# A change to a kernel

A Trainium2 kernel in raw Bass. Each change is traced through the code before it is run; then its result is given, and at the end why.

## The inputs

The reference program's inputs, by name, type and shape:

~~~text
L0_attn_x: float32 [2, 2048, 256]
L0_attn_Wqkv: float32 [768, 256]
L0_attn_Wproj: float32 [256, 256]
L0_attn_bproj: float32 [256]
L0_ffn_gate_w: float32 [8, 256]
L0_ffn_w1: float32 [8, 256, 256]
L0_ffn_w3: float32 [8, 256, 256]
L0_ffn_w2: float32 [8, 256, 256]
L1_attn_Wq: float32 [256, 256]
L1_attn_Wk: float32 [256, 256]
L1_attn_Wv: float32 [256, 256]
L1_attn_Wo: float32 [256, 256]
L1_ffn_centroid: float32 [8, 256]
L1_ffn_Wg: float32 [8, 256, 684]
L1_ffn_bg: float32 [8, 684]
L1_ffn_W1: float32 [8, 256, 684]
L1_ffn_b1: float32 [8, 684]
L1_ffn_W2: float32 [8, 684, 256]
L1_ffn_b2: float32 [8, 256]
~~~

## The kernel

This version passes the check below. Parts that the changes do not touch are left out, as marked.

~~~python
from contextlib import ExitStack
import concourse.bass as bass
from concourse import mybir
ALU = mybir.AluOpType
ACT = mybir.ActivationFunctionType
AX = mybir.AxisListType
F32 = mybir.dt.float32
BF16 = mybir.dt.bfloat16
F16 = mybir.dt.float16
I32 = mybir.dt.int32
U32 = mybir.dt.uint32
P = 128
T, C = 4096, 256
KC = C // P
NT = T // P
NB = 2
TB = NT // NB
TS = T // NB
H, D = 16, 16
E = 8
# ... lines 21 to 24 left out
NTILE = 2 * T // P + E - 1
# ... lines 26 to 28 left out
GR = 4
HR = 64
# ... lines 31 to 37 left out
NBC = 2
ds = bass.ds
class Serial:
    def __init__(self, eng, sem):
        self.eng, self.sem, self.n = eng, sem, 0
    def __call__(self, ins):
        ins.then_inc(self.sem, 1)
        self.n += 1
        self.eng.wait_ge(self.sem, self.n)
class Stage:
# ... lines 48 to 59 left out
    def sb(self, name, shape, dt=F32, side="left"):
        return self.stack.enter_context(self.nc.sbuf_tensor(f"{self.name}_{name}", shape, dt, side=side))
    def ps(self, name, shape, dt=F32):
        return self.stack.enter_context(self.nc.psum_tensor(f"{self.name}_{name}", shape, dt))
    def sem(self, name):
        self.held.append(self.nc.alloc_semaphore(f"{self.name}_{name}"))
        return self.held[-1]
    def sems(self, name, n):
        return [self.sem(f"{name}{i}") for i in range(n)]
class Step:
# ... lines 70 to 79 left out
    def again(self, eng, sem, value):
        if not isinstance(value, int) or value > 0:
            eng.wait_ge(sem, value)
# ... lines 83 to 95 left out
def constants(nc, st, k):
# ... lines 97 to 105 left out
    with Stage(nc, "cst") as s:
# ... lines 107 to 109 left out
        filled, picked, turned = s.sem("filled"), s.sem("picked"), s.sem("turned")
# ... lines 111 to 132 left out
            def _(dve):
                dve.wait_ge(filled, 6)
                dve.tensor_copy(k.lane[:, :], tmp[:, :]).then_inc(turned, 1)
                dve.tensor_copy(k.odd_rows[:, :], todd[:, :]).then_inc(turned, 1)
                dve.tensor_copy(k.lane1[:, :], tcol[:, :]).then_inc(turned, 1)
                dve.tensor_copy(k.onesb[:, :], k.ones[:, :]).then_inc(turned, 1)
                dve.wait_ge(picked, 3)
                dve.tensor_copy(k.identh[:, :], k.ident[:, :]).then_inc(turned, 1)
def transpose_squares(nc, k, name, squares, small, stream):
    N = len(squares)
    with Stage(nc, name) as s:
# ... lines 144 to 148 left out
        loaded = s.sems("loaded", N)
        sm_loaded = s.sem("sm_loaded")
        turned, sm_turned = s.sem("turned"), s.sem("smt")
        def out_of(n):
            return ps[:, n, :].rearrange("p (k c) -> p k c", k=KC)
        with nc.Block() as block:
            @block.sync
            def _(sp):
                for n, (src, _) in enumerate(squares):
                    sp.dma_start(raw[:, n, :, :], src.rearrange("(b p) c -> p b c", p=P)).then_inc(loaded[n], 16)
                for j, (src, _) in enumerate(small):
                    sp.dma_start(rawsm[:, j, :], src).then_inc(sm_loaded, 16)
                load_stream(sp)
            @block.tensor
            def _(pe):
                for n in range(N):
                    pe.wait_ge(loaded[n], 16)
                    for kk in range(KC):
                        for b in range(KC):
                            mm = pe.transpose(ps[:, n, kk * C + b * P:kk * C + (b + 1) * P],
                                              raw[:, n, b, kk * P:(kk + 1) * P], k.ident[:, :])
                    mm.then_inc(turned, 1)
                pe.wait_ge(sm_loaded, 16 * len(small))
                for j in range(len(small)):
                    for kk in range(KC):
                        mm = pe.transpose(pss[:, (j * KC + kk) * E:(j * KC + kk + 1) * E],
                                          rawsm[:, j, kk * P:(kk + 1) * P], k.ident[0:E, 0:E])
                mm.then_inc(sm_turned, 1)
            @block.vector
            def _(dve):
                stream_sums(dve)
            @block.scalar
            def _(act):
                for n, (_, dst) in enumerate(squares):
                    act.wait_ge(turned, n + 1)
                    act.activation(dst, out_of(n), ACT.Copy)
                act.wait_ge(sm_turned, 1)
                for j, (_, dst) in enumerate(small):
                    act.activation(dst, pss[:, j * KC * E:(j + 1) * KC * E].rearrange("p (k e) -> p k e", k=KC),
                                   ACT.Copy)
def tile(ap, t):
    return ap[:, ds(t, 1), :].rearrange("p a c -> p (a c)")
class Norm:
    def __init__(self, s, k):
        self.k, self.std = k, s.sb("std", [P, NT])
        self.merged, self.rooted, self.inverted = s.sem("merged"), s.sem("rooted_var"), s.sem("inverted_std")
# ... lines 195 to 209 left out
def stream_loads(nc, k, s, x, bproj):
    G = 4
    in_, b_in = s.sems("xin", NT // G), s.sem("bin")
    def sync(sp):
        xd = x.rearrange("b (p t) c -> p b t c", p=P)
        for g in range(NT // G):
            bb, t0 = g * G // TB, g * G % TB
            sp.dma_start(k.x[:, g * G:(g + 1) * G, :], xd[:, bb, t0:t0 + G, :]).then_inc(in_[g], 16)
# ... lines 218 to 225 left out
def linear_attention_in(nc, k):
    CH = BANK
    TC = CH // P
    NCH = T // CH
    SCH = NCH // NB
    with Stage(nc, "lai") as s:
# ... lines 232 to 236 left out
        kx = s.sb("kx", [P, NB, KC, C + 1])
        kxT = s.sb("kxT", [P, KC, NB * KC, P])
# ... lines 239 to 243 left out
        (start, normed, x_turned, x_out, projected, clipped, raised, phi_ready, kx_added, kx_saved, kx_turned,
         kx_out, kv_ready) = (
            s.sem(v) for v in ("start", "normed", "xturned", "xout", "projected", "clipped", "raised", "phi", "kxadded",
# ... lines 247 to 249 left out
        with nc.Block() as block:
            @block.sync
            def _(sp):
                for src, slot in k.expert_squares:
                    sp.dma_start(slot, src.rearrange("(b p) c -> p b c", p=P)).then_inc(k.experts_in, 16)
            @block.gpsimd
            def _(pool):
                pool.memset(xn[:, :, :, C:C + 1], 1.0).then_inc(start, 1)
            @block.vector
            def _(dve):
# ... lines 260 to 302 left out
                dve.tensor_tensor(k.kvd[:, :, :, 0:P].rearrange("p b k c -> p (b k) c"),
                                  psQ[:, 0, :].rearrange("p (n c) -> p n c", c=P),
                                  k.blockdiag[:, :].unsqueeze(1).to_broadcast([P, NB * KC, P]), ALU.mult)
            @block.scalar
            def _(act):
                norm.scalar(act)
                for c in range(NCH + 1):
                    if c < NCH:
                        for kk in range(KC):
                            act.wait_ge(x_turned, c * 2 + kk + 1)
                            if c >= 2:
                                act.wait_ge(projected, (c - 1) * 4)
                            act.activation(xnT[:, c % 2, kk, :], psT[:, kk, :], ACT.Copy).then_inc(x_out, 1)
                    if c:
                        for u in range(4):
                            act.wait_ge(clipped, (c - 1) * 4 + u + 1)
                            act.activation(low[:, u, :], low[:, u, :], ACT.Exp).then_inc(raised, 1)
                for cc in range(KC):
                    act.wait_ge(kx_turned, 1)
                    act.activation(kxT[:, cc, :, :].rearrange("p n c -> p (n c)"), psT[:, cc, :],
                                   ACT.Copy).then_inc(kx_out, 1)
            @block.tensor
            def _(pe):
                pe.wait_ge(start, 1)
                def turn(c):
                    pe.wait_ge(normed, (c + 1) * TC)
                    for kk in range(KC):
# ... lines 330 to 334 left out
                        mm.then_inc(x_turned, 1)
# ... lines 336 to 370 left out
                for cc in range(KC):
                    for n in range(NB * KC):
# ... lines 373 to 376 left out
                for n in range(NB * KC):
# ... lines 378 to 383 left out
def linear_attention_out(nc, k):
    NPR = NT // 2
    HH = H // KC
    with Stage(nc, "lao") as s:
# ... lines 388 to 394 left out
        (biased, multiplied, guarded, inverted, divided, o_turned, o_out, y_ready, y_added) = (
            s.sem(v) for v in ("biased", "mult", "guarded", "inverted", "div", "oturned", "oout", "y", "yadd"))
        def sums(j):
            v = psN[:, j, :, 0:KC * (P + HH)].rearrange("p t (k c) -> p t k c", k=KC)
            return v[:, :, :, 0:P].rearrange("p t k (h d) -> p t k h d", d=D), v[:, :, :, P:P + HH]
        with nc.Block() as block:
            @block.gpsimd
            def _(pool):
                for n in range(NPR):
                    x = k.x[:, 2 * n:2 * n + 2, :]
                    pool.tensor_tensor(x, x, k.bproj[:, :].unsqueeze(1).to_broadcast([P, 2, C]),
                                       ALU.add).then_inc(biased, 1)
            @block.tensor
            def _(pe):
                for st in range(NPR + 2):
                    if st < NPR:
# ... lines 411 to 413 left out
                        for q in range(2):
                            t = 2 * n + q
                            for kk in range(KC):
                                mm = pe.matmul(psN[:, n % 2, q, kk * (P + HH):(kk + 1) * (P + HH)],
                                               k.qT[:, kk, t * P:(t + 1) * P], k.kvd[:, t // TB, kk, :],
# ... lines 419 to 441 left out
            def _(act):
                for n in range(NPR):
                    act.wait_ge(o_turned, n + 1)
                    if n >= 2:
                        act.wait_ge(y_ready, n - 1)
                    act.activation(oT[:, n % 2, :, :, :].rearrange("p k q c -> p (k q c)"), psT[:, n % 2, :],
                                   ACT.Copy).then_inc(o_out, 1)
            @block.vector
            def _(dve):
                for st in range(NPR + 3):
                    if st < NPR:
                        n = st
                        num, d = sums(n % 2)
# ... lines 455 to 472 left out
                                          k.x[:, 2 * n:2 * n + 2, :], ALU.add).then_inc(y_added, 1)
                    if st >= 3:
                        n = st - 3
                        dve.wait_ge(y_added, n + 1)
# ... lines 477 to 482 stand in the diff
        xn = area[:, 0:R * C].rearrange("p (r c) -> p r c", c=C)
        xnT = area[:, R * C:(R + 8) * C].rearrange("p (r k c) -> p r k c", r=2, k=KC)
        LT = s.sb("LT", [P, P])
        gate = s.sb("gate", [P, KC, GW])
# ... lines 487 to 495 left out
        normed, turned, x_out, scored, scores_out, logits, csq_ready = (
            s.sem(v) for v in ("normed", "turned", "xout", "scored", "scoresout", "logits", "csq"))
        stored = s.sems("stored", R // G)
# ... lines 499 to 503 left out
        m1, m2, c1, row, row2 = (s.sb(v, [P, NT]) for v in ("m1", "m2", "c1", "row", "row2"))
        p12 = s.sb("p12", [P, NT, 2])
        w12 = s.sb("w12", [P, NT, 2])
        hi, lo, dstv = (s.sb(v, [P, NT, 2]) for v in ("hi", "lo", "dstv"))
# ... lines 508 to 522 left out
        raw, pad, big = (area[:, at + n * NTILE:at + (n + 1) * NTILE] for n in range(3))
        assert at + 3 * NTILE <= (R + 10) * C
        chain, soft, softed, sums_asked, sums_ready, matched, hot, weighted, tab_added = (
            s.sem(v) for v in ("chain", "soft", "softed", "asked", "sums", "matched", "hot", "weighted", "tabadd"))
        squares = k.expert_squares if layer == 0 else []
        gate_clear, gate_in = s.sem("gateclear"), s.sem("gatein")
        w_turned, w_out = s.sem("wturned"), s.sem("wout")
# ... lines 530 to 534 left out
        with nc.Block() as block:
            @block.sync
            def _(sp):
                for g in range(NT // G):
                    j = g % (R // G)
                    sp.wait_ge(normed, (g + 1) * G)
                    sp.dma_start(xn_d[:, g * G:(g + 1) * G, :], xn[:, j * G:(j + 1) * G, :]).then_inc(stored[j], 16)
                if meanwhile:
                    meanwhile(sp)
                for j in range(R // G):
                    sp.wait_ge(stored[j], 16 * (NT // R))
            @block.scalar
            def _(act):
# ... lines 548 to 563 left out
                if layer == 0:
# ... lines 565 to 585 left out
            def _(pool):
                pool.memset(gate[:, :, :], 0.0).then_inc(gate_clear, 1)
            @block.tensor
            def _(pe):
# ... lines 590 to 618 left out
                if layer == 1:
# ... lines 620 to 648 left out
            def _(dve):
# ... lines 650 to 660 left out
                ser(dve.tensor_scalar(desc[:, :], k.lane[:, 0:E], -1.0, float(E), ALU.mult, ALU.add))
                if layer == 1:
# ... lines 663 to 667 left out
                if layer == 0:
# ... lines 669 to 675 left out
                else:
                    ser(dve.tensor_tensor(xsq[:, :], k.rstd[:, :], k.rstd[:, :], ALU.mult))
                    ser(dve.scalar_tensor_tensor(xsq[:, :], xsq[:, :], float(C), k.mv[:, :, 1], ALU.mult, ALU.mult))
# ... lines 679 to 696 left out
                if layer == 0:
# ... lines 698 to 715 left out
                ser(dve.tensor_scalar(nf[:, :], incl[:, NT - 1, :], float(P - 1), None, ALU.add))
# ... lines 717 to 721 left out
                ser(dve.tensor_scalar(first[:, :], first[:, :], float(P), None, ALU.mult))
# ... lines 723 to 726 left out
                for j, one in enumerate((one1, one2)):
                    ser(dve.tensor_tensor(work[:, :, :], one[:, :, :], pos[:, :, :], ALU.mult))
                    ser(dve.tensor_reduce(dstv[:, :, j], work[:, :, :], AX.X, ALU.add))
                flat = dstv[:, :, :].rearrange("p t j -> p (t j)")
                ser(dve.tensor_copy(pi[:, :], flat))
                ser(dve.tensor_scalar(pj[:, :], pi[:, :], 7, None, ALU.logical_shift_right))
                ser(dve.tensor_copy(hi[:, :, :].rearrange("p t j -> p (t j)"), pj[:, :]))
                ser(dve.tensor_scalar(pj[:, :], pi[:, :], P - 1, None, ALU.bitwise_and))
# ... lines 735 to 741 stand in the diff
                    v = ap[:, n * PG // 2:(n + 1) * PG // 2, :].rearrange("p t j -> p (t j)")
                    return v.unsqueeze(2).to_broadcast([P, PG, width])
                def lanes(width):
                    return k.lane[:, 0:width].unsqueeze(1).to_broadcast([P, PG, width])
                for n in range(NPG):
# ... lines 747 to 749 left out
                    dve.tensor_tensor(hiEq[:, r, :, :], lanes(NTILE), wide(hi, n, NTILE),
                                      ALU.is_equal).then_inc(matched, 1)
                    dve.tensor_tensor(oneLo[:, r, :, :], lanes(P), wide(lo, n, P), ALU.is_equal)
                    dve.wait_ge(matched, n + 1)
                    dve.tensor_tensor(oneHi[:, r, :, 0, :], hiEq[:, r, :, :], wide(dstv, n, NTILE),
# ... lines 755 to 758 left out
                ser(dve.tensor_scalar(tes[:, :], tes[:, :], float(E - 1), None, ALU.min))
                ser(dve.tensor_copy(k.tile_expert[:, :], tes[0:1, :]))
                dve.wait_ge(tab_added, NPG)
                ser(dve.tensor_copy(k.wgt[:, :], psTab[:, NTILE:2 * NTILE]))
                ser(dve.tensor_copy(raw[:, :], psTab[:, 0:NTILE]))
# ... lines 764 to 775 stand in the diff
            t, g = at, at % GR
            if t >= GR:
                pool.wait_ge(got[g], t // GR * 16)
                pool.wait_ge(x_turned, t - GR + 1)
            pool.indirect_dma_start(xg[:, g, :], None, k.xn_d,
                                    bass.IndirectOffsetOnAxis(k.tok[:, t:t + 1].bitcast(U32), 0)).then_inc(got[g], 16)
        if at >= LAG:
# ... lines 783 to 791 stand in the diff
    with Stage(nc, "ex0") as s:
        xg = s.sb("xg", [P, GR, C])
        xT = s.sb("xT", [P, 2, KC, P])
        sg = s.sb("sg", [P, 2, F0])
# ... lines 796 to 802 left out
        (x_turned, x_out, h_ready, gated, h_done, h_turned, h_out, y_ready, y_done) = (
            s.sem(v) for v in ("xturned", "xout", "hready", "gated", "hdone", "hturned", "hout", "yready",
                               "ydone"))
        got, put = s.sems("got", GR), s.sems("put", 2)
        AR = 4
        piece = s.sb("piece", [P, AR, AC])
        piece_in, piece_seen = s.sems("piecein", AR), s.sem("pieceseen")
        BP = 96
        rows = s.sb("biasrows", [BP, NBC, E * F1 // BP])
        rows_in, cleared = s.sem("rowsin"), s.sem("cleared")
        assert NAC == NTILE + 1
        with nc.Block() as block:
            @block.sync
            def _(sp):
                flat = [w.rearrange("e c f -> (e c f)").rearrange("(p n) -> p n", p=P) for w in k.wgu_src]
                for n, w in enumerate(k.w1_src):
                    sp.dma_start(k.w1_raw[:, n, :, :], w.rearrange("(b p) c -> p b c", p=P)).then_inc(k.w1_in, 16)
                sp.dma_start(k.cent_raw[:, :], k.cent_src).then_inc(k.w1_in, 16)
                for n, b in enumerate(k.b_src):
                    sp.dma_start(rows[:, n, :], b.rearrange("e f -> (e f)").rearrange("(p n) -> p n", p=BP)).then_inc(rows_in, 16)
                for n in range(NAC):
                    if n >= AR:
                        sp.wait_ge(piece_seen, n - AR + 1)
                    m = n % (NAC // 3)
                    sp.dma_start(piece[:, n % AR, :], flat[n // (NAC // 3)][:, m * AC:(m + 1) * AC]).then_inc(
                        piece_in[n % AR], 16)
            @block.gpsimd
            def _(pool):
                slot_transfers(pool, k, xg, y, got, put, x_turned, y_done)
            @block.tensor
            def _(pe):
                for st in steps(pe, NTILE, 8, 3):
                    eh, ey = (pe.value_load(k.tile_expert[0:1, ds(st.tile(lag), 1)], min_val=0, max_val=E - 1)
                              if st.on(lag) else None for lag in (1, 3))
                    if st.on(0):
                        t, g, j = st.tile(0), st.slot(0, GR), st.slot(0, 2)
                        pe.wait_ge(got[g], st.lap(0, GR) * 16 + 16)
                        st.again(pe, x_out, t - 1)
                        for kk in range(KC):
                            mm = pe.transpose(psX[:, j, kk * P:(kk + 1) * P], xg[:, g, kk * P:(kk + 1) * P],
                                              k.ident[:, :])
                        mm.then_inc(x_turned, 1)
# ... lines 845 to 861 left out
                    if st.on(3):
                        t, j = st.tile(3), st.slot(3, 2)
                        pe.wait_ge(h_out, t + 1)
                        st.again(pe, y_done, t - 1)
# ... lines 866 to 871 left out
            def _(act):
                for st in steps(act, NTILE, 8, 2):
                    if st.on(0):
                        t, j = st.tile(0), st.slot(0, 2)
                        act.wait_ge(x_turned, t + 1)
# ... lines 877 to 891 left out
            def _(dve):
# ... lines 893 to 895 left out
                dve.tensor_reduce(k.amax[0:BP, NAC:NAC + NBC], rows[:, :, :], AX.X, ALU.max, apply_absolute_value=True)
                for st in steps(dve, NTILE, 4, 1):
# ... lines 898 to 906 left out
                    if st.on(1):
                        t, j = st.tile(1), st.slot(1, 2)
                        dve.wait_ge(y_ready, t + 1)
                        st.again(dve, put[j], st.lap(1, 2) * 16)
                        dve.tensor_scalar(y[:, j, :], psY[:, j, 0:C], k.wgt[:, ds(t, 1)], None,
                                          ALU.mult).then_inc(y_done, 1)
                a = (NAC - 1) % AR
# ... lines 914 to 950 stand in the diff
        junk = s.sb("junk", [P, 2, C])
        R = 4
        y = s.sb("y", [P, R, 2, 4, C])
        std = s.sb("std", [P, NT])
        got, paired, added, x_stored, merged, rooted_var, inverted = (
            s.sems("got", R), s.sem("paired"), s.sem("added"), s.sem("xstored"), s.sem("merged"), s.sem("rootedvar"),
            s.sem("inverted"))
        rows = k.y_d[0:2 * T, :].rearrange("(n p t) c -> p n t c", p=P, n=2)
        s2, y0, a, am, b, d, f = (s.sb(v, [P, NT]) for v in ("s2", "y0", "a", "am", "b", "d", "f"))
        normed, clipped, squared, chain, asked, rooted = (
            s.sem(v) for v in ("normed", "clipped", "squared", "chain", "asked", "rooted"))
        G = 4
        w1_turned = s.sem("w1turned")
# ... lines 964 to 966 left out
        topped, spread, scales_made = s.sem("topped"), s.sem("spread"), s.sem("scalesmade")
        with nc.Block() as block:
            @block.tensor
            def _(pe):
                pe.wait_ge(k.w1_in, 16 * 5)
                for n in range(4):
                    for kk in range(KC):
                        for b in range(KC):
                            mm = pe.transpose(psW[:, n, kk * C + b * P:kk * C + (b + 1) * P],
                                              k.w1_raw[:, n, b, kk * P:(kk + 1) * P], k.ident[:, :])
                    mm.then_inc(w1_turned, 1)
                for kk in range(KC):
                    mm = pe.transpose(psC[:, kk * E:(kk + 1) * E], k.cent_raw[:, kk * P:(kk + 1) * P],
                                      k.ident[0:E, 0:E])
                mm.then_inc(w1_turned, 1)
                pe.wait_ge(topped, 1)
                for n in range(3):
                    mm = pe.transpose(psA[0:1, 0, n * P:(n + 1) * P], top[:, n:n + 1], k.ident[:, :])
                mm.then_inc(spread, 1)
                pe.wait_ge(scales_made, 1)
                pe.matmul(psA[:, 1, 0:5], k.ones[0:1, :], five[:, :], start=True, stop=True).then_inc(spread, 1)
            @block.vector
            def _(dve):
# ... lines 990 to 999 left out
                ser(dve.scalar_tensor_tensor(most[:, 2:3], most[:, 0:1], float(C), most[:, 2:3], ALU.mult, ALU.add))
# ... lines 1001 to 1013 left out
                for g in range(NT // G + 1):
                    if g < NT // G:
                        dve.wait_ge(paired, g + 1)
                        ser(dve.tensor_tensor(group(k.x, g), group(k.x, g), y[:, g % R, 0, :, :], ALU.add))
                        dve.sem_inc(added, 1)
# ... lines 1019 to 1037 left out
                ser(dve.tensor_scalar(y0[:, :], s2[:, :], 1.0, EPS, ALU.add, ALU.add))
                dve.sem_inc(asked, 1)
                dve.wait_ge(rooted, 1)
                ser(dve.tensor_scalar(a[:, :], y0[:, :], 1.0 + EPS, None, ALU.max))
                ser(dve.tensor_scalar(am[:, :], a[:, :], 1.0, None, ALU.subtract))
                ser(dve.scalar_tensor_tensor(b[:, :], a[:, :], 1.0, am[:, :], ALU.add, ALU.mult))
                ser(dve.tensor_tensor(y0[:, :], y0[:, :], a[:, :], ALU.subtract))
                ser(dve.tensor_tensor(d[:, :], y0[:, :], y0[:, :], ALU.mult))
# ... lines 1046 to 1056 left out
                ser(dve.tensor_copy(sp_[:, :, 0], y0[:, :]))
# ... lines 1058 to 1062 left out
            def _(act):
                for n, dst in enumerate(k.w1_dst):
                    act.wait_ge(w1_turned, n + 1)
                    act.activation(dst, psW[:, n, :].rearrange("p (k c) -> p k c", k=KC), ACT.Copy,
                                   scale=QS if n < 2 else 1.0)
                act.wait_ge(w1_turned, 5)
                act.activation(k.cent[:, :, :], psC[:, 0:KC * E].rearrange("p (k e) -> p k e", k=KC), ACT.Copy)
# ... lines 1070 to 1082 left out
                act.activation(y0[:, :], y0[:, :], ACT.Sqrt).then_inc(rooted, 1)
# ... lines 1084 to 1093 left out
            def _(pool):
                for g in range(NT // G):
                    pool.wait_ge(got[g % R], (g // R + 1) * 32)
                    pool.tensor_tensor(y[:, g % R, 0, :, :], y[:, g % R, 0, :, :], y[:, g % R, 1, :, :],
                                       ALU.add).then_inc(paired, 1)
            @block.sync
            def _(sp):
                for g in range(NT // G + 2):
                    if g < NT // G:
                        if g >= R:
                            sp.wait_ge(added, g - R + 1)
                        for n in range(2):
                            sp.dma_start(y[:, g % R, n, :, :], rows[:, n, g * G:(g + 1) * G, :]).then_inc(got[g % R], 16)
                    if g >= 2:
                        sp.wait_ge(added, g - 1)
                        sp.dma_start(k.x2_t[:, (g - 2) * G:(g - 1) * G, :],
                                     k.x[:, (g - 2) * G:(g - 1) * G, :]).then_inc(x_stored, 16)
                sp.wait_ge(x_stored, 16 * (NT // G))
def stacked_heads(nc, k):
    HP2 = H // 2
    ROW = 2 * D
    R = 4
    CLIP = 5.0 * QS
    with Stage(nc, "sh") as s:
# ... lines 1118 to 1127 left out
        (start, turned, vT_out, qk_ready, v_ready, v_out, clipped, squared, summed, rooted, led, high, low, stacked,
         st_turned, evac_dve, evac_act) = (
            s.sem(n) for n in ("start", "turned", "vTout", "qk", "vr", "vout", "clipped", "squared", "summed", "rooted",
                               "led", "high", "low", "stacked", "stturned", "evacd", "evaca"))
        got = s.sems("got", R)
        def part(buf, j, a):
            return buf[:, j, :, a:a + D]
        def stack_out(dst, st, n):
            t, j = st.tile(4), st.slot(4, 2)
            return dst[:, :, ds(t * P, P)], psS[:, j, n, :].rearrange("p (h t) -> p h t", h=HP2)
        with nc.Block() as block:
            @block.sync
            def _(sp):
                for st in steps(sp, NT, R, 0):
                    t, j = st.tile(), st.slot(0, R)
                    st.again(sp, turned, t - R + 1)
                    sp.dma_start(v[:, j, :], tile(k.x, t)).then_inc(got[j], 16)
            @block.gpsimd
            def _(pool):
                pool.memset(stq[:, :, :, :], 0.0).then_inc(start, 1)
                pool.memset(stk[:, :, :, :], 0.0).then_inc(start, 1)
                pool.wait_ge(start, 2)
                pool.memset(stk[:, :, :, ROW:ROW + 1], KONE).then_inc(start, 1)
            @block.tensor
            def _(pe):
                pe.wait_ge(start, 3)
                pe.sem_inc(st_turned, 1)
                for st in steps(pe, NT, 4, 4):
                    if st.on(0):
                        t, j = st.tile(), st.slot(0, R)
                        pe.wait_ge(got[j], st.lap(0, R) * 16 + 16)
# ... lines 1159 to 1257 left out
def attention(nc, k):
# ... lines 1259 to 1262 left out
    ROW = 2 * D
# ... lines 1264 to 1270 left out
    HB = HK // 2
    pieces = [(e, n, m) for e in range(E) for n in range(3) for m in range(2)]
    assert len(pieces) == NSP * HPAIR
    with Stage(nc, "at") as s:
# ... lines 1275 to 1287 left out
        (scored, raised, weighed, v_ready, o_out, maxed, reduced, k_ready, shift_in, shifted, x_turned, x_free, chain,
         divided, start) = (
            s.sem(n) for n in ("scored", "raised", "weighed", "vready", "oout", "maxed", "reduced", "kready", "shiftin",
                               "shifted", "xturned", "xfree", "chain", "divided", "start"))
        w_high, w_low = s.sem("whigh"), s.sem("wlow")
        raw_in, w_out = s.sems("rawin", SR), s.sems("wout", SR)
# ... lines 1294 to 1321 left out
        with nc.Block() as block:
# ... lines 1323 to 1347 left out
            def _(sp):
                def take_raw(c):
# ... lines 1350 to 1352 left out
                    src, dst = k.wgu_src[n][e, :, :], raw(c)
                    if n < 2:
                        src = src[m * P:(m + 1) * P, :]
                    else:
                        src = src[m * HB * HP:(m + 1) * HB * HP, :].rearrange("(n p) c -> p n c", p=HP)
                        dst = dst.rearrange("p (n c) -> p n c", c=C)
                    sp.dma_start(dst, src).then_inc(raw_in[c % SR], 16)
                def put_parts(c):
# ... lines 1361 to 1363 left out
                    if n < 2:
                        dst = k.wgu_d[e, m, :, n * 2 * F1:(n + 1) * 2 * F1]
                    else:
                        dst = k.w2_d[e, :, :, m * HB * C:(m + 1) * HB * C]
                        src = src.rearrange("p (h c) -> p h c", h=2)
                    sp.dma_start(dst, src).then_inc(w_out[c % SR], 16)
                for p in range(NPAIR):
                    sp.wait_ge(x_free, x_use["shift", p, 0] + 1)
                    for hh in range(2):
                        row = hh * HR + ROW
# ... lines 1374 to 1387 left out
            def _(pe):
# ... lines 1389 to 1429 left out
                def turn_shift(p):
# ... lines 1431 to 1434 left out
                    pe.transpose(psX[:, :].bitcast(F16)[0:ST, 0:P], shift[:, :, :].rearrange("p h t -> p (h t)"),
                                 k.identh[:, :]).then_inc(x_turned, 1)
                def turn_out(p, y):
# ... lines 1438 to 1441 left out
                    mm.then_inc(x_turned, 1)
# ... lines 1443 to 1470 left out
            def _(act):
                act.sem_inc(raised, 2)
                for u in range(NPAIR * ST * 2):
                    act.wait_ge(scored, u + 1)
                    act.wait_ge(weighed, u + 1)
                    act.activation(pexp[:, u % 6, :], psS[:, u % 2, :], ACT.Exp,
                                   scale=D ** -0.5 / (QS * QS)).then_inc(raised, 1)
            @block.vector
            def _(dve):
# ... lines 1480 to 1494 left out
                def make_shift(p):
                    dve.wait_ge(reduced, (p + 1) * ST)
                    if p:
                        dve.wait_ge(x_turned, x_use["shift", p - 1, 0] + 1)
# ... lines 1499 to 1504 left out
                def put_shift(p):
                    dve.wait_ge(x_turned, x_use["shift", p, 0] + 1)
# ... lines 1507 to 1509 left out
                def take_out(p, y):
                    dve.wait_ge(weighed, 6 + (p * ST + ST - 2 + y + 1) * 2)
                    if p:
                        dve.wait_ge(x_turned, x_use["out", p - 1, y] + 1)
                    dve.tensor_copy(oT[:, y, :], psO[:, y, :]).then_inc(o_out, 1)
                def divide(p, y):
                    dve.wait_ge(x_turned, x_use["out", p, y] + 1)
# ... lines 1517 to 1560 left out
def attention_out(nc, k, meanwhile):
    G = 4
    u = k.x
    NG, NPR, XR = NT // G, NT // 2, 4
    with Stage(nc, "ao") as s:
# ... lines 1566 to 1572 left out
        (turned, oT_out, u_ready, u_out, squared, chain, asked, done_act, scaled, clipped, led, added) = (
            s.sem(v) for v in ("turned", "oTout", "uready", "uout", "squared", "chain", "asked", "doneact", "scaled",
                               "clipped", "led", "added"))
        x2_in = s.sems("x2in", XR)
        with nc.Block() as block:
            @block.sync
            def _(sp):
                for n in range(NG):
                    if n == XR:
                        meanwhile(sp)
                    if n >= XR:
                        sp.wait_ge(added, n - XR + 1)
                    sp.dma_start(x2[:, n % XR, :, :], k.x2_t[:, n * G:(n + 1) * G, :]).then_inc(x2_in[n % XR], 16)
# ... lines 1586 to 1607 left out
            def _(dve):
# ... lines 1609 to 1636 left out
                for n in range(NG + 1):
# ... lines 1638 to 1644 left out
                    if n:
# ... lines 1646 to 1650 left out
                        dve.tensor_tensor(part, part, x2[:, m % XR, :, 1:C], ALU.add).then_inc(added, 1)
# ... lines 1652 to 1655 left out
                dve.wait_ge(added, NG)
# ... lines 1657 to 1688 left out
                act.wait_ge(asked, 3)
                act.activation(s2[:, :], s2[:, :], ACT.Sqrt).then_inc(done_act, 1)
def load_experts(sp, k, a, experts):
    for e in experts:
# ... lines 1693 to 1698 stand in the diff
        xg = s.sb("xg", [P, GR, C])
        xT = s.sb("xT", [P, 2, 2, KC, P], F16)
        sg = s.sb("sg", [P, HG, HW])
        BR = 2
# ... lines 1703 to 1711 left out
        HB = HK // 2
        (x_turned, x_high, x_out, h_ready, gated, h_done, h_turned, hl_high, hr_high, hl_out, hr_out,
         y_ready, y_added, y_done, added) = (
            s.sem(v) for v in ("xturned", "xhigh", "xout", "hready", "gated", "hdone", "hturned", "hlhigh", "hrhigh",
                               "hlout", "hrout", "yready", "yadded", "ydone", "added"))
        parts = [(kk, x, w) for kk in range(KC) for x, w in ((0, 0), (0, 1), (1, 0))]
        y_parts = [(g, x, w) for g in range(HK) for x, w in ((0, 0), (0, 1), (1, 0))]
        bias_in, b2_in = s.sems("biasin", BR), s.sems("b2in", BR)
        got, put = s.sems("got", GR), s.sems("put", 2)
# ... lines 1721 to 1727 stand in the diff
                    if st.on(0):
                        t, r = st.tile(0), st.slot(0, BR)
                        e = sp.value_load(k.tile_expert[0:1, ds(t, 1)], min_val=0, max_val=E - 1)
                        if isinstance(t, int) and t < BR:
                            sp.wait_ge(got[t], 16)
                        st.again(sp, h_done, (t - BR + 1) * HG)
                        for n, w in enumerate(("L1_ffn_bg", "L1_ffn_b1")):
                            sp.dma_start(bias[:, r, :, n, :], a[w][ds(e, 1), :].rearrange(
                                "a (g c) -> (a g) c", g=HG).partition_broadcast(P)).then_inc(bias_in[r], 16)
                    if st.on(2):
                        t, r = st.tile(2), st.slot(2, BR)
                        e = sp.value_load(k.tile_expert[0:1, ds(t, 1)], min_val=0, max_val=E - 1)
                        st.again(sp, y_added, t - BR + 1)
                        sp.dma_start(b2[:, r, :], a["L1_ffn_b2"][ds(e, 1), :].rearrange("a c -> (a c)").partition_broadcast(
                            P)).then_inc(b2_in[r], 16)
            @block.tensor
            def _(pe):
                for e in range(E):
                    pe.wait_ge(k.w_in[e], 16 * 2)
                for st in steps(pe, NTILE, 4, 3):
                    if st.on(0):
                        t, g, j = st.tile(0), st.slot(0, GR), st.slot(0, 2)
                        pe.wait_ge(got[g], st.lap(0, GR) * 16 + 16)
                        st.again(pe, x_out, t - 1)
                        for kk in range(KC):
                            mm = pe.transpose(psX[:, j, kk * P:(kk + 1) * P], xg[:, g, kk * P:(kk + 1) * P],
                                              k.ident[:, :])
                        mm.then_inc(x_turned, 1)
                    if st.on(1):
# ... lines 1757 to 1759 left out
                        for n in range(HG):
                            st.again(pe, added, t * HG - HG + n + 1)
# ... lines 1762 to 1789 left out
            def _(act):
                for st in steps(act, NTILE, 8, 3):
                    if st.on(0):
                        t, j = st.tile(0), st.slot(0, 2)
                        act.wait_ge(x_turned, t + 1)
# ... lines 1795 to 1797 left out
                    if st.on(1):
                        t = st.tile(1)
                        for n in range(HG):
                            act.wait_ge(added, t * HG + n + 1)
# ... lines 1802 to 1811 left out
                    if st.on(3):
                        t, j = st.tile(3), st.slot(3, 2)
                        act.wait_ge(y_added, t + 1)
                        act.activation(y[:, j, :], y[:, j, :], ACT.Copy, scale=k.wgt[:, ds(t, 1)]).then_inc(y_done, 1)
            @block.vector
            def _(dve):
                for st in steps(dve, NTILE, 4, 3):
                    for n in range(HG + 1):
                        if st.on(1):
# ... lines 1821 to 1824 left out
                            if n < HG:
                                dve.wait_ge(h_ready, t * HG + n + 1)
                                hb = bias[:, st.slot(1, BR), n, :, :]
                                dve.scalar_tensor_tensor(hb, psH[:, n, 0:G2].rearrange("p (n c) -> p n c", n=2),
                                                         k.w_scale[:, 1:2], hb, ALU.mult, ALU.add).then_inc(added, 1)
# ... lines 1830 to 1848 left out
                    if st.on(3):
                        t, j = st.tile(3), st.slot(3, 2)
                        dve.wait_ge(y_ready, t + 1)
                        st.again(dve, put[j], st.lap(3, 2) * 16)
# ... lines 1853 to 1855 left out
def program(nc, a, out):
    k = Consts()
    top = Stage(nc, "top")
    with top:
# ... lines 1860 to 1863 left out
        k.cent = top.sb("cent", [P, KC, E])
        k.tok = top.sb("tok", [P, NTILE], I32)
        k.dst = top.sb("dst", [P, NTILE], I32)
        k.wgt = top.sb("wgt", [P, NTILE])
        k.w_scale = top.sb("w_scale", [P, 5])
        k.tile_expert = top.sb("tile_expert", [1, NTILE], I32)
        k.lane_row = top.sb("lane_row", [P, 1])
        lane_rows(nc, k)
# ... lines 1872 to 1877 stand in the diff
        k.wgu_d = nc.dram_tensor("halves", [E, KC, P, 4 * F1], F16).ap()
        k.x2_t = k.x2_d.rearrange("(p t) c -> p t c", p=P)
        l1w, l1r = Stage(nc, "l1w"), Stage(nc, "l1r")
        l1w.__enter__()
# ... lines 1882 to 1884 left out
        k.cent_raw = l1r.sb("cent", [E, C])
        k.w1_in = l1r.sem("w1in")
        res = Stage(nc, "res")
        with res:
# ... lines 1889 to 1891 left out
            with l0:
# ... lines 1893 to 1900 left out
                k.experts_in = l0.sem("expertsin")
# ... lines 1902 to 1905 left out
                with Stage(nc, "la") as la:
                    k.qT = la.sb("qT", [P, KC, T])
                    k.kvd = la.sb("kvd", [P, NB, KC, P + H // KC])
                    linear_attention_in(nc, k)
                    linear_attention_out(nc, k)
                wide = Stage(nc, "wide")
                wide.__enter__()
                k.tangents = wide.sb("x", [P, NT, C], side="right")
                k.w1o = wide.sb("wo", [P, KC, C], side="right")
                k.w1_src, k.cent_src = [a[f"L1_attn_W{n}"] for n in "qkvo"], a["L1_ffn_centroid"]
                k.w1_dst = [k.w1qkv[:, :, i * C:(i + 1) * C] for i in range(3)] + [k.w1o[:, :, :]]
                route(nc, k, "rt0", 0, k.gate, k.x)
# ... lines 1918 to 1921 left out
        with Stage(nc, "l1c") as lc:
            k.QT = lc.sb("QT", [P, H // 2, T], F16, side="right")
            k.KT = lc.sb("KT", [P, H // 2, T], F16, side="right")
            stacked_heads(nc, k)
            l1w.close()
# ... lines 1927 to 1937 stand in the diff
        with nc.Block() as block:
            @block.vector
            def _(dve):
                dve.tensor_scalar(k.lane_row[:, :], k.lane1[:, :], float(NT), None, ALU.mult)
# ... lines 1942 to 1944 left out
def kernel(**inputs):
# ... lines 1946 to 1950 left out
    for name in INPUTS:
        array = np.ascontiguousarray(inputs[name])
        arrays["in_" + name] = array
        args[name] = nc.dram_tensor("in_" + name, array.shape, mybir.dt.from_np(array.dtype), kind="ExternalInput").ap()
    out = nc.dram_tensor("out", (NB, TS, C), F32, kind="ExternalOutput").ap()
# ... lines 1956 to 1958 left out
~~~

## The check

Each version is built for the chip and then run in the instruction-level simulator with its race detector on. The run must end, and the outputs must be finite and agree with the reference within bounds. A version can fail by a data race, a semaphore race, a deadlock, NaN or inf, wrong values, a read of memory that it has not written, or a refusal by the build. The simulator fills memory that was never written with NaN and refuses most reads of bytes that still belong to an earlier tile.

## Change 1, to the kernel above

~~~diff
--- before.py
+++ after.py
@@ -477,6 +477,7 @@
                         for t in range(2 * n, 2 * n + 2):
                             dve.bn_stats(k.st6[:, t, :], k.x[:, t, :])
 def route(nc, k, name, layer, gateT, x, meanwhile=None):
+    rows = T if layer else 2 * T
     with Stage(nc, name) as s:
         G, R, GW = 4, 8, 32
         area = s.sb("area", [P, (R + 10) * C])
@@ -735,7 +736,7 @@
                 ser(dve.tensor_copy(lo[:, :, :].rearrange("p t j -> p (t j)"), pj[:, :]))
                 ser(dve.tensor_scalar(row[:, :], k.lane[:, 0:NT], k.lane_row[:, 0:1], 1.0, ALU.add, ALU.add))
                 ser(dve.tensor_copy(dstv[:, :, 0], row[:, :]))
-                ser(dve.tensor_scalar(dstv[:, :, 1], row[:, :], float(T), None, ALU.add))
+                ser(dve.tensor_scalar(dstv[:, :, 1], row[:, :], float(rows - T), None, ALU.add))
                 for j in range(R // G):
                     dve.wait_ge(stored[j], 16 * (NT // R))
                 def wide(ap, n, width):
@@ -764,12 +765,12 @@
                 ser(dve.tensor_scalar(pad[:, :], raw[:, :], 0.0, None, ALU.is_equal))
                 ser(dve.tensor_scalar(big[:, :], k.odd_rows[:, 0:NTILE], k.lane1[:, 0:1], None, ALU.add))
                 ser(dve.tensor_tensor(big[:, :], big[:, :], pad[:, :], ALU.mult))
-                ser(dve.tensor_scalar(pad[:, :], pad[:, :], float(2 * T + 1), -1.0, ALU.mult, ALU.add))
+                ser(dve.tensor_scalar(pad[:, :], pad[:, :], float(rows + 1), -1.0, ALU.mult, ALU.add))
                 ser(dve.tensor_tensor(raw[:, :], raw[:, :], pad[:, :], ALU.add))
                 ser(dve.tensor_tensor(raw[:, :], raw[:, :], big[:, :], ALU.add))
                 ser(dve.tensor_copy(k.dst[:, :], raw[:, :]))
                 ser(dve.tensor_scalar(k.tok[:, :], k.dst[:, :], T - 1, None, ALU.bitwise_and))
-def slot_transfers(pool, k, xg, y, got, put, x_turned, y_done):
+def slot_transfers(pool, k, xg, y, got, put, x_turned, y_done, sums=None):
     LAG = GR + 2
     for at in range(NTILE + LAG):
         if at < NTILE:
@@ -783,9 +784,17 @@
             t, j = at - LAG, at % 2
             if t >= 2:
                 pool.wait_ge(put[j], t // 2 * 16)
-            pool.wait_ge(y_done, t + 1)
-            pool.indirect_dma_start(k.y_d, bass.IndirectOffsetOnAxis(k.dst[:, t:t + 1].bitcast(U32), 0), y[:, j, :],
-                                    None).then_inc(put[j], 16)
+            where = bass.IndirectOffsetOnAxis(k.dst[:, t:t + 1].bitcast(U32), 0)
+            if sums is None:
+                pool.wait_ge(y_done, t + 1)
+                pool.indirect_dma_start(k.y_d, where, y[:, j, :], None).then_inc(put[j], 16)
+            else:
+                if t:
+                    pool.wait_ge(put[1 - j], (t + 1) // 2 * 16)
+                else:
+                    pool.wait_ge(k.sums_in, 16 * (NT // 4 + 1))
+                pool.wait_ge(y_done, t + 1)
+                pool.indirect_dma_start(sums, where, y[:, j, :], None, compute_op=ALU.add).then_inc(put[j], 16)
     for j in range(2):
         pool.wait_ge(put[j], 16 * ((NTILE + 1 - j) // 2))
 def experts0(nc, k):
@@ -914,37 +923,23 @@
                 dve.wait_ge(piece_in[a], ((NAC - 1) // AR + 1) * 16)
                 dve.tensor_reduce(k.amax[:, NAC - 1:NAC], piece[:, a, :], AX.X, ALU.max,
                                   apply_absolute_value=True).then_inc(piece_seen, 1)
-def combine(nc, k, name, x_out_dram):
+def copy_sums(nc, k, name, out):
     G = 4
-    R = 4
     with Stage(nc, name) as s:
-        y = s.sb("y", [P, R, 2, G, C])
-        got, paired, added, out_sem = s.sems("got", R), s.sem("paired"), s.sem("added"), s.sem("out")
-        y0 = k.y_d[0:2 * T, :].rearrange("(n p t) c -> p n t c", p=P, n=2)
+        out_sem = s.sem("out")
+        to = out.rearrange("b (p g t) c -> g p b (t c)", p=P, g=G)
+        rows = k.sum_d[0:T, :].rearrange("(p b g t) c -> g p b (t c)", p=P, b=NB, g=G)
         with nc.Block() as block:
             @block.sync
             def _(sp):
-                for g in range(NT // G):
-                    if g >= R:
-                        sp.wait_ge(added, g - R + 1)
-                    for n in range(2):
-                        sp.dma_start(y[:, g % R, n, :, :], y0[:, n, g * G:(g + 1) * G, :]).then_inc(got[g % R], 16)
-            @block.vector
-            def _(dve):
-                for g in range(NT // G):
-                    x = k.x[:, g * G:(g + 1) * G, :]
-                    dve.wait_ge(got[g % R], (g // R + 1) * 32)
-                    dve.tensor_tensor(y[:, g % R, 0, :, :], y[:, g % R, 0, :, :], y[:, g % R, 1, :, :],
-                                      ALU.add).then_inc(paired, 1)
-                    dve.wait_ge(paired, g + 1)
-                    dve.tensor_tensor(x, x, y[:, g % R, 0, :, :], ALU.add).then_inc(added, 1)
+                for g in range(0, G, 2):
+                    sp.dma_start(to[g], rows[g]).then_inc(out_sem, 16)
+                sp.wait_ge(out_sem, 16 * G)
             @block.scalar
             def _(act):
-                for g in range(NT // G):
-                    act.wait_ge(added, g + 1)
-                    bb, t0 = g * G // TB, g * G % TB
-                    act.dma_start(x_out_dram[:, bb, t0:t0 + G, :], k.x[:, g * G:(g + 1) * G, :]).then_inc(out_sem, 16)
-                act.wait_ge(out_sem, 16 * (NT // G))
+                for g in range(1, G, 2):
+                    act.dma_start(to[g], rows[g]).then_inc(out_sem, 16)
+                act.wait_ge(out_sem, 16 * G)
 def combine_and_log_map(nc, k):
     with Stage(nc, "lm") as s:
         sp_ = k.tangents
@@ -1693,6 +1688,12 @@
         sp.dma_start(k.wgu[:, e, :, :, :, :].rearrange("p k n h c -> p k (n h c)"),
                      k.wgu_d[e, :, :, :].rearrange("k p c -> p k c")).then_inc(k.w_in[e], 16)
         sp.dma_start(k.w2h[:, e, :, :, :].rearrange("p h n c -> p h (n c)"), k.w2_d[e, :, :, :]).then_inc(k.w_in[e], 16)
+def store_sums(sp, k):
+    G = 4
+    rows = k.sum_d[0:T, :].rearrange("(p t) c -> p t c", p=P)
+    for g in range(NT // G):
+        sp.dma_start(rows[:, g * G:(g + 1) * G, :], k.x[:, g * G:(g + 1) * G, :]).then_inc(k.sums_in, 16)
+    sp.dma_start(k.sum_d[T:T + 2 * P, :].rearrange("(p t) c -> p t c", p=P), k.x[:, 0:2, :]).then_inc(k.sums_in, 16)
 def experts1(nc, k, a):
     G2 = 2 * HW
     with Stage(nc, "ex1") as s:
@@ -1721,7 +1722,7 @@
         with nc.Block() as block:
             @block.gpsimd
             def _(pool):
-                slot_transfers(pool, k, xg, y, got, put, x_turned, y_done)
+                slot_transfers(pool, k, xg, y, got, put, x_turned, y_done, k.sum_d)
             @block.sync
             def _(sp):
                 for st in steps(sp, NTILE, 4, 2):
@@ -1872,6 +1873,7 @@
         k.xn_d = nc.dram_tensor("normed", [T, C], F32).ap()
         k.y_d = nc.dram_tensor("expert_rows", [2 * T + 2 * P, C], F32).ap()
         k.x2_d = nc.dram_tensor("stream", [T, C], F32).ap()
+        k.sum_d = nc.dram_tensor("sums", [T + 2 * P, C], F32).ap()
         k.wgu_src = [a["L1_ffn_Wg"], a["L1_ffn_W1"], a["L1_ffn_W2"]]
         k.b_src = [a["L1_ffn_bg"], a["L1_ffn_b1"]]
         k.w2_d = nc.dram_tensor("w2halves", [E, HP, 2, HK * C], F16).ap()
@@ -1927,11 +1929,15 @@
             attention(nc, k)
         k.wgu = wide.sb("wgu", [P, E, KC, 2, 2, F1], F16, side="right")
         k.w2h = wide.sb("w2h", [HP, E, 2, HK, C], F16, side="right")
-        k.w_in = wide.sems("win", E)
-        attention_out(nc, k, lambda sp: load_experts(sp, k, a, range(E // 2)))
-        route(nc, k, "rt1", 1, k.cent, k.x, lambda sp: load_experts(sp, k, a, range(E // 2, E)))
+        k.w_in, k.sums_in = wide.sems("win", E), wide.sem("sumsin")
+        def rest(sp):
+            load_experts(sp, k, a, range(EARLY, E))
+            store_sums(sp, k)
+        EARLY = E // 2 + 1
+        attention_out(nc, k, lambda sp: load_experts(sp, k, a, range(EARLY)))
+        route(nc, k, "rt1", 1, k.cent, k.x, rest)
         experts1(nc, k, a)
-        combine(nc, k, "cb1", out.rearrange("b (p t) c -> p b t c", p=P))
+        copy_sums(nc, k, "cb1", out)
         wide.close()
 def lane_rows(nc, k):
     with Stage(nc, "tb") as s:
~~~

### Trace

1. The diff, in order.
   - `route` gains `rows = T if layer else 2 * T`. `dstv[:, :, 1]` adds `rows - T`, and the `pad` scalar becomes `rows + 1`.
   - `slot_transfers` gains `sums`. With it, the scatter accumulates into `sums`, with waits on `put[1 - j]` and `k.sums_in`.
   - `combine` is replaced by `copy_sums`, four DRAM-to-DRAM copies counted on `out_sem`.
   - `store_sums` is new: nine stores from `k.x` into `k.sum_d`, counted on `k.sums_in`.
   - `experts1` passes `k.sum_d`. `program` allocates `k.sum_d` `[T + 2P, C]` and `sums_in`, loads 5 experts early, and runs `rest` in route 1.

2. Destination indices, layer 0. `rows` is 8192, so `float(rows - T)` is 4096 and `rows + 1` is 8193, the same numbers as before. `experts0` calls with `sums=None`, which takes the plain scatter with `wait_ge(y_done, t + 1)` and the same `put[j]` increment. The layer 0 path keeps its values.

3. Destination indices, layer 1. `row` is t + lane_row + 1, with lane_row = lane1 * 32, so a token at partition p and column t has 32p + t + 1. Both choices now carry the same number, since `rows - T` is 0. Each routed slot is matched by one pair, so the table holds 1..4096. For a real slot `pad` is 0, becomes -1, and the row is 32p + t. For an empty slot raw is 0, `pad` becomes 4097 - 1 = 4096, and `big` adds `odd_rows + lane1`. Does that stay inside `sum_d`? The old buffer had 2T + 2P rows with the same `big` over base 2T, so `big` fits 0..255. The new base T with T + 2P = 4352 rows has the same margin. The lines filling `odd_rows` are left out, but the bound was already exercised by the same values. `k.tok` masks with 4095, giving 32p + t for real rows and 0..255 for empty ones, all inside `xn_d`.

4. Does one accumulating scatter name a row twice? The Trainium skill's DMA page says a repeated index in one accumulate-add scatter keeps only one addend. A tile of 128 slots belongs to one expert (`k.tile_expert[0:1, t]` is a single value per tile), and a token's two choices `one1` and `one2` go to different experts. Its two slots therefore lie in different tiles. Empty slots in one tile carry `lane1`, which differs per partition, and an addend common to the column. All 128 indices are distinct.

5. Are two scatters ever in flight together? The same page warns that an accumulate beside another access of the same bytes loses writes. LAG is 6, so j = at % 2 = t % 2. At t = 0 the queue waits `k.sums_in`. At t = 1, `put[0] >= 16`: tile 0 landed. At t = 2, `put[0] >= 16` and `put[1] >= (3)//2*16 = 16`: tile 1 landed. At t = 3, `put[0] >= 32`: tiles 0 and 2. At t = 35, `put[0] >= 18*16 = 288`, the even tiles 0..34. At t = 70, the last, `put[1] >= 35*16 = 560`, tiles 1..69. Every scatter is issued only after its predecessor fully landed, and each threshold is the total possible count on that semaphore at that time. No intermediate count can meet it.

6. Can these waits lock the pool queue? At each trip the gather is issued first, then the scatter of tile at - 6. The new wait depends only on a DMA already issued, not on another engine. `y_done` still follows gathers up to six tiles ahead. No cycle forms.

7. Initialisation of `sum_d`. `store_sums` issues 8 stores for NT // G = 8 plus one for rows 4096..4351 from `k.x[:, 0:2, :]` as `(p t)` with t = 2: 256 rows, all written. The wait value is 16 * (32 // 4 + 1) = 144 = 9 * 16, the full count. The semaphore comes from `wide`, which closes only after `copy_sums`, so it survives the end of route's block. Empty slots have zero `k.wgt` and add onto finite trash rows that nothing reads.

8. Is `k.x` final when stored? `attention_out` produces it in an earlier block, and `sp` reaches `meanwhile` after `wait_ge(normed, (g + 1) * G)` for all eight groups, so the normalisation of x has already run. The printed lines of `route` and `experts1` do not write `k.x`. Some of their lines are left out, and so are the block's closing details. The printed use is as an input, and the former combine added onto the same tensor. The outstanding reads of `k.x` meet no later printed writer, because `copy_sums` does not touch `k.x`.

9. Early loads. `EARLY` is assigned after `def rest` but before either call, so the closure finds 5. `attention_out` loads experts 0..4 and `rest` loads 5..7, each giving `w_in[e]` two increments of 16, matching `wait_ge(k.w_in[e], 16 * 2)`. `k.wgu` and `k.w2h` are allocated before both calls at unchanged size. The stage holding QT and KT has closed, so expert 4 goes to its own reserved bytes.

10. Legality. The DMA page ties accumulation to GpSimd, and `indirect_dma_start` is on `pool`. Source y feeds fp32 `sum_d`; the page speaks of indirect scatter with accumulate-add as an existing form. Indirect with `compute_op` as a keyword is taken as written, its signature not printed.

11. `copy_sums`. Stored row r = 32p + n, with n = 16b + 4g + t, matches `"(p b g t) c"` with t = 4096/(128*2*4) = 4. Output `"b (p g t) c"` has 2048 = 128*4*4, row 16p + 4g + t, matching the input layout `b (p t) c` with column 16b + 4g + t. Both sides are [128, 2, 1024], and t and c merge contiguously. For g = 3: columns 12..15 and 28..31, correct. The two queues each issue two copies and both wait for 64, reachable only when all four have landed in full. Reads of `sum_d` follow the pool's final waits, `put[0]` = 16*36 and `put[1]` = 16*35, which cover 71 tiles, and then the block's end.

12. Weighing. The removed combine took only its own waits and semaphores with it. The sum becomes (x + y_a) + y_b in fp32 rather than x + (y_a + y_b), a rounding-level change. The riskiest new access is the read-modify-write scatter into shared rows of `sum_d`, closed by `pool.wait_ge(put[1 - j], (t + 1) // 2 * 16)` and by the `k.sums_in` wait. Residual risk lies in left-out lines that might touch `k.x`, and in the builder's handling of the accumulate. The forecast is a pass.

Verdict before the run: it passes the check (chance of passing: 84 in 100).

### Result

The version passed the check. It also gave the right result on a Trainium2 chip.

## Why change 1 passed

A near version produced NaN or inf:

~~~text
NonfiniteError: expert_rows has 131072 nan elements, 100%
~~~

From that version to this one (the hunks that bear on the fault; 3 others are left out):

~~~diff
--- before.py
+++ after.py
@@ -765,10 +766,10 @@
                 ser(dve.tensor_scalar(big[:, :], k.odd_rows[:, 0:NTILE], k.lane1[:, 0:1], None, ALU.add))
                 ser(dve.tensor_tensor(big[:, :], big[:, :], pad[:, :], ALU.mult))
-                ser(dve.tensor_scalar(pad[:, :], pad[:, :], float(2 * T + 1), -1.0, ALU.mult, ALU.add))
+                ser(dve.tensor_scalar(pad[:, :], pad[:, :], float(rows + 1), -1.0, ALU.mult, ALU.add))
                 ser(dve.tensor_tensor(raw[:, :], raw[:, :], pad[:, :], ALU.add))
                 ser(dve.tensor_tensor(raw[:, :], raw[:, :], big[:, :], ALU.add))
                 ser(dve.tensor_copy(k.dst[:, :], raw[:, :]))
                 ser(dve.tensor_scalar(k.tok[:, :], k.dst[:, :], T - 1, None, ALU.bitwise_and))
-def slot_transfers(pool, k, xg, y, got, put, x_turned, y_done):
+def slot_transfers(pool, k, xg, y, got, put, x_turned, y_done, sums=None):
     LAG = GR + 2
     for at in range(NTILE + LAG):
@@ -784,7 +785,15 @@
             if t >= 2:
                 pool.wait_ge(put[j], t // 2 * 16)
-            pool.wait_ge(y_done, t + 1)
-            pool.indirect_dma_start(k.y_d, bass.IndirectOffsetOnAxis(k.dst[:, t:t + 1].bitcast(U32), 0), y[:, j, :],
-                                    None, compute_op=ALU.add).then_inc(put[j], 16)
+            where = bass.IndirectOffsetOnAxis(k.dst[:, t:t + 1].bitcast(U32), 0)
+            if sums is None:
+                pool.wait_ge(y_done, t + 1)
+                pool.indirect_dma_start(k.y_d, where, y[:, j, :], None).then_inc(put[j], 16)
+            else:
+                if t:
+                    pool.wait_ge(put[1 - j], (t + 1) // 2 * 16)
+                else:
+                    pool.wait_ge(k.sums_in, 16 * (NT // 4 + 1))
+                pool.wait_ge(y_done, t + 1)
+                pool.indirect_dma_start(sums, where, y[:, j, :], None, compute_op=ALU.add).then_inc(put[j], 16)
     for j in range(2):
         pool.wait_ge(put[j], 16 * ((NTILE + 1 - j) // 2))
@@ -1694,4 +1689,10 @@
                      k.wgu_d[e, :, :, :].rearrange("k p c -> p k c")).then_inc(k.w_in[e], 16)
         sp.dma_start(k.w2h[:, e, :, :, :].rearrange("p h n c -> p h (n c)"), k.w2_d[e, :, :, :]).then_inc(k.w_in[e], 16)
+def store_sums(sp, k):
+    G = 4
+    rows = k.sum_d[0:T, :].rearrange("(p t) c -> p t c", p=P)
+    for g in range(NT // G):
+        sp.dma_start(rows[:, g * G:(g + 1) * G, :], k.x[:, g * G:(g + 1) * G, :]).then_inc(k.sums_in, 16)
+    sp.dma_start(k.sum_d[T:T + 2 * P, :].rearrange("(p t) c -> p t c", p=P), k.x[:, 0:2, :]).then_inc(k.sums_in, 16)
 def experts1(nc, k, a):
     G2 = 2 * HW
@@ -1722,5 +1723,5 @@
             @block.gpsimd
             def _(pool):
-                slot_transfers(pool, k, xg, y, got, put, x_turned, y_done)
+                slot_transfers(pool, k, xg, y, got, put, x_turned, y_done, k.sum_d)
             @block.sync
             def _(sp):
@@ -1873,4 +1874,5 @@
         k.y_d = nc.dram_tensor("expert_rows", [2 * T + 2 * P, C], F32).ap()
         k.x2_d = nc.dram_tensor("stream", [T, C], F32).ap()
+        k.sum_d = nc.dram_tensor("sums", [T + 2 * P, C], F32).ap()
         k.wgu_src = [a["L1_ffn_Wg"], a["L1_ffn_W1"], a["L1_ffn_W2"]]
         k.b_src = [a["L1_ffn_bg"], a["L1_ffn_b1"]]
@@ -1928,9 +1930,13 @@
         k.wgu = wide.sb("wgu", [P, E, KC, 2, 2, F1], F16, side="right")
         k.w2h = wide.sb("w2h", [HP, E, 2, HK, C], F16, side="right")
-        k.w_in = wide.sems("win", E)
-        attention_out(nc, k, lambda sp: load_experts(sp, k, a, range(E // 2)))
-        route(nc, k, "rt1", 1, k.cent, k.x, lambda sp: load_experts(sp, k, a, range(E // 2, E)))
+        k.w_in, k.sums_in = wide.sems("win", E), wide.sem("sumsin")
+        def rest(sp):
+            load_experts(sp, k, a, range(EARLY, E))
+            store_sums(sp, k)
+        EARLY = E // 2 + 1
+        attention_out(nc, k, lambda sp: load_experts(sp, k, a, range(EARLY)))
+        route(nc, k, "rt1", 1, k.cent, k.x, rest)
         experts1(nc, k, a)
-        combine(nc, k, "cb1", out.rearrange("b (p t) c -> p b t c", p=P))
+        copy_sums(nc, k, "cb1", out)
         wide.close()
 def lane_rows(nc, k):
~~~

The riskiest point is what an accumulating scatter adds to. In the passing version only layer 1 accumulates, into `k.sum_d`. `store_sums` first fills its rows 0 to 4095 from `k.x` and rows 4096 to 4351 from `k.x[:, 0:2, :]`. The pool queue waits for `k.sums_in` to reach `16 * (NT // 4 + 1)`, which is 144, or nine full DMAs, before tile 0. Layer 0 takes the `sums is None` branch, a plain write to `k.y_d`.

The near version used `compute_op=ALU.add` on `k.y_d` itself, for both layers, and no printed line fills that tensor first. The Trainium skill's DMA page says an accumulate reads its destination, and memory never written holds NaN under the check, so NaN plus a value gives `expert_rows has 131072 nan elements, 100%`. The message names the tensor but no instruction. Its 131072 elements are 512 rows of 256, fewer than the 8448 rows of the tensor, and which part is meant is not shown. Layer 0 issues first, so it is the likely place.

The same skill page requires waiting between accumulates on the same bytes. `pool.wait_ge(put[1 - j], (t + 1) // 2 * 16)` supplies that wait. The near run stopped at NaN, so it shows nothing about this wait.

The trace in hindsight. Step 7 decided it: nine stores, 9 * 16 = 144, before the first accumulate. Step 5 closed the overlap of scatters, and its counts 288 and 560 recount correctly.

Step 6 is false in "not on another engine": at t = 0 the wait is on `k.sums_in`, raised by DMAs that `sp` issues in `route`. That does not form a cycle, since that issue comes in the earlier block.

Steps 3, 4 and 7 rested on left-out lines for the one-hot choices, the contents of `odd_rows` and `lane1`, and the zero weight of empty slots. Step 8 rested on left-out lines for other writers of `k.x`, and step 10 assumed the accumulate form builds. The build and both correct results settle step 10 and support the others for the tested input.

To carry over. When a plain scatter to DRAM becomes an accumulating one, check who writes every destination row first, that the first accumulate waits for the full count of those writes, and that each later accumulate that can share rows waits for the earlier one's full count.
